# Attention phase: joining the per-batch pipelines of all four engine programs into one continuous tile pipeline

A Trainium2 kernel in raw Bass, reviewed for correctness before it was run.

## The reference

~~~python
import numpy as np
import jax
import jax.numpy as jnp
def _softmax(x, axis=-1):
    return jax.nn.softmax(x, axis=axis)
def _gelu(x):
    return jax.nn.gelu(x, approximate=True)
def _silu(x):
    return jax.nn.silu(x)
def _sigmoid(x):
    return jax.nn.sigmoid(x)
def _layernorm(x, axis=-1, eps=1e-05):
    m = jnp.mean(x, axis=axis, keepdims=True)
    v = jnp.var(x, axis=axis, keepdims=True)
    return (x - m) / jnp.sqrt(v + eps)
def _scatter_add(tgt, idx, src, axis=0):
    return tgt.at[idx].add(src)
def _segment_sum(src, seg, n):
    return jax.ops.segment_sum(src, seg, n)
kernel_name = 'mk_adaln_d1_jaxref_r4_43462e'
def setup_inputs(seed: int=0):
    np.random.seed(seed)
    _w = jnp.asarray
    def _L0_attn_setup():
        import jax, jax.numpy as jnp
        import numpy as np
        D_MODEL = 256
        N_HEADS = 16
        D_HEAD = D_MODEL // N_HEADS
        EPS = 1e-06
        B, N = (1, 512)
        def _phi(x):
            return jax.nn.elu(x) + 1.0
        def _split_heads(y, b, n):
            return y.reshape(b, n, N_HEADS, D_HEAD).transpose(0, 2, 1, 3)
        key = jax.random.key(seed)
        ks = jax.random.split(key, 10)
        s = 1.0 / np.sqrt(D_MODEL)
        return {'x': jax.random.normal(ks[0], (B, N, D_MODEL), dtype=jnp.float32), 'mask': jnp.tril(jnp.ones((N, N), dtype=bool)), 'Wq': jax.random.normal(ks[1], (D_MODEL, D_MODEL), dtype=jnp.float32) * s, 'bq': jax.random.normal(ks[2], (D_MODEL,), dtype=jnp.float32) * s, 'Wk': jax.random.normal(ks[3], (D_MODEL, D_MODEL), dtype=jnp.float32) * s, 'bk': jax.random.normal(ks[4], (D_MODEL,), dtype=jnp.float32) * s, 'Wv': jax.random.normal(ks[5], (D_MODEL, D_MODEL), dtype=jnp.float32) * s, 'bv': jax.random.normal(ks[6], (D_MODEL,), dtype=jnp.float32) * s, 'Wo': jax.random.normal(ks[7], (D_MODEL, D_MODEL), dtype=jnp.float32) * s, 'bo': jax.random.normal(ks[8], (D_MODEL,), dtype=jnp.float32) * s}
    _L0_attn_in = _L0_attn_setup()
    def _L0_ffn_setup():
        import jax, jax.numpy as jnp
        import numpy as np
        BLOCK = 16
        _GRID = jnp.array([0.0, 0.5, 1.0, 1.5, 2.0, 3.0, 4.0, 6.0], dtype=jnp.float32)
        _MID = jnp.array([0.25, 0.75, 1.25, 1.75, 2.5, 3.5, 5.0], dtype=jnp.float32)
        def fp4_quant_dequant(x):
            shape = x.shape
            xb = x.reshape(shape[:-1] + (shape[-1] // BLOCK, BLOCK))
            scale = jnp.max(jnp.abs(xb), axis=-1, keepdims=True) / 6.0
            scale = jnp.maximum(scale, jnp.float32(1e-12))
            xn = xb / scale
            idx = jnp.searchsorted(_MID, jnp.abs(xn))
            q = _GRID[idx] * jnp.sign(xn) * scale
            return q.reshape(shape)
        def fp4_linear(x, w):
            xq = fp4_quant_dequant(x)
            wq = fp4_quant_dequant(w)
            return jnp.einsum('bsk,nk->bsn', xq, wq)
        key = jax.random.key(seed)
        k1, k2, k3, k4 = jax.random.split(key, 4)
        H, I = (256, 704)
        x = jax.random.normal(k1, (4, 1024, H), dtype=jnp.float32)
        w_gate = jax.random.normal(k2, (I, H), dtype=jnp.float32) * 0.02
        w_up = jax.random.normal(k3, (I, H), dtype=jnp.float32) * 0.02
        w_down = jax.random.normal(k4, (H, I), dtype=jnp.float32) * 0.02
        return {'x': x, 'w_gate': w_gate, 'w_up': w_up, 'w_down': w_down}
    _L0_ffn_in = _L0_ffn_setup()
    _L0_c = _w((lambda *s: np.random.randn(*s).astype(np.float32) * 0.05)(4, 256))
    _L0_wmod = _w((lambda *s: np.random.randn(*s).astype(np.float32) * 0.05)(256, 6 * 256) * 256 ** (-0.5))
    _d = {'L0_attn_x': _L0_attn_in['x'], 'L0_attn_mask': _L0_attn_in['mask'], 'L0_attn_Wq': _L0_attn_in['Wq'], 'L0_attn_bq': _L0_attn_in['bq'], 'L0_attn_Wk': _L0_attn_in['Wk'], 'L0_attn_bk': _L0_attn_in['bk'], 'L0_attn_Wv': _L0_attn_in['Wv'], 'L0_attn_bv': _L0_attn_in['bv'], 'L0_attn_Wo': _L0_attn_in['Wo'], 'L0_attn_bo': _L0_attn_in['bo'], 'L0_ffn_w_gate': _L0_ffn_in['w_gate'], 'L0_ffn_w_up': _L0_ffn_in['w_up'], 'L0_ffn_w_down': _L0_ffn_in['w_down'], 'L0_c': _L0_c, 'L0_wmod': _L0_wmod}
    _x0 = _d['L0_attn_x']
    _d['L0_attn_x'] = jax.random.normal(jax.random.fold_in(jax.random.key(seed), 1), (4, 2048, 256), dtype=_x0.dtype)
    del _x0
    return _d
def reference(L0_attn_x, L0_attn_mask, L0_attn_Wq, L0_attn_bq, L0_attn_Wk, L0_attn_bk, L0_attn_Wv, L0_attn_bv, L0_attn_Wo, L0_attn_bo, L0_ffn_w_gate, L0_ffn_w_up, L0_ffn_w_down, L0_c, L0_wmod):
    def _L0_attn_ref(x, mask, Wq, bq, Wk, bk, Wv, bv, Wo, bo):
        import jax, jax.numpy as jnp
        import numpy as np
        D_MODEL = 256
        N_HEADS = 16
        D_HEAD = D_MODEL // N_HEADS
        EPS = 1e-06
        B, N = (1, 512)
        def _phi(x):
            return jax.nn.elu(x) + 1.0
        def _split_heads(y, b, n):
            return y.reshape(b, n, N_HEADS, D_HEAD).transpose(0, 2, 1, 3)
        b, n, _ = x.shape
        q = _phi(_split_heads(x @ Wq.T + bq, b, n))
        k = _phi(_split_heads(x @ Wk.T + bk, b, n))
        v = _split_heads(x @ Wv.T + bv, b, n)
        kv = jnp.einsum('bhnd,bhne->bhnde', k, v)
        kv_prefix = jnp.cumsum(kv, axis=2)
        k_prefix = jnp.cumsum(k, axis=2)
        numer = jnp.einsum('bhnd,bhnde->bhne', q, kv_prefix)
        denom = jnp.einsum('bhnd,bhnd->bhn', q, k_prefix)[..., None]
        out_heads = numer / (denom + EPS)
        merged = out_heads.transpose(0, 2, 1, 3).reshape(b, n, D_MODEL)
        return merged @ Wo.T + bo
    def _L0_ffn_ref(x, w_gate, w_up, w_down):
        import jax, jax.numpy as jnp
        import numpy as np
        BLOCK = 16
        _GRID = jnp.array([0.0, 0.5, 1.0, 1.5, 2.0, 3.0, 4.0, 6.0], dtype=jnp.float32)
        _MID = jnp.array([0.25, 0.75, 1.25, 1.75, 2.5, 3.5, 5.0], dtype=jnp.float32)
        def fp4_quant_dequant(x):
            shape = x.shape
            xb = x.reshape(shape[:-1] + (shape[-1] // BLOCK, BLOCK))
            scale = jnp.max(jnp.abs(xb), axis=-1, keepdims=True) / 6.0
            scale = jnp.maximum(scale, jnp.float32(1e-12))
            xn = xb / scale
            idx = jnp.searchsorted(_MID, jnp.abs(xn))
            q = _GRID[idx] * jnp.sign(xn) * scale
            return q.reshape(shape)
        def fp4_linear(x, w):
            xq = fp4_quant_dequant(x)
            wq = fp4_quant_dequant(w)
            return jnp.einsum('bsk,nk->bsn', xq, wq)
        gate = fp4_linear(x, w_gate)
        y = fp4_linear(x, w_up)
        h = jax.nn.silu(gate) * y
        return fp4_linear(h, w_down)
    x = L0_attn_x
    mod = (_silu(L0_c) @ L0_wmod).reshape(L0_c.shape[0], 6, 1, -1)
    sa, ca, ga, sb, cb, gb = (mod[:, 0], mod[:, 1], mod[:, 2], mod[:, 3], mod[:, 4], mod[:, 5])
    ga = (2 * (ga >= 0) - 1) * jnp.maximum(jnp.abs(ga), 0.25)
    gb = (2 * (gb >= 0) - 1) * jnp.maximum(jnp.abs(gb), 0.25)
    h = _layernorm(x, axis=-1) * (1 + ca) + sa
    x = x + ga * _L0_attn_ref(h, L0_attn_mask, L0_attn_Wq, L0_attn_bq, L0_attn_Wk, L0_attn_bk, L0_attn_Wv, L0_attn_bv, L0_attn_Wo, L0_attn_bo)
    h = _layernorm(x, axis=-1) * (1 + cb) + sb
    x = x + gb * _L0_ffn_ref(h, L0_ffn_w_gate, L0_ffn_w_up, L0_ffn_w_down)
    return x
_drawn_inputs = setup_inputs
def setup_inputs(seed=0):
    import zlib
    import numpy as np
    out = dict(_drawn_inputs(seed))
    spreads = {}
    factors = {'L0_attn_Wq': 8.0,
     'L0_attn_bq': 8.0,
     'L0_attn_Wk': 8.0,
     'L0_attn_bk': 8.0,
     'L0_attn_Wv': 3.402,
     'L0_attn_bv': 3.623,
     'L0_attn_bo': 3.772,
     'L0_ffn_w_gate': 7.947,
     'L0_ffn_w_up': 7.715,
     'L0_ffn_w_down': 7.681}
    for name, (base, spread) in spreads.items():
        noise = np.random.default_rng([zlib.crc32(name.encode()), seed]).standard_normal(out[name].shape)
        drawn = base * np.exp(spread * noise) if base else spread * noise
        out[name] = jnp.asarray(drawn.astype(out[name].dtype))
    for name, factor in factors.items():
        out[name] = (out[name] * factor).astype(out[name].dtype)
    return out
~~~

## The kernel before

This version passed the check below.

Parts that the change does not touch are left out, as marked.

~~~python
from contextlib import ExitStack
import concourse.bass as bass
from concourse import mybir
ALU = mybir.AluOpType
ACT = mybir.ActivationFunctionType
F32 = mybir.dt.float32
F32R = mybir.dt.float32r
AX_X = mybir.AxisListType.X
P = 128
D = 256
DC = D // P
HEADS, DH = 16, 16
HPC = HEADS // DC
VE = DH + 1
FF = 704
FC = (FF + P - 1) // P
FL = FF - (FC - 1) * P
BLK = 16
NB, SEQ = 4, 2048
TPB = SEQ // P
NT = NB * TPB
GT = 4
GW = GT * P
LN_EPS = 1e-5
ATT_EPS = 1e-6
SIX = 1.0 / 6.0
TINY = 1e-12
ROUND_K = float(2 ** 22 - 4)
ROUND_C = float(2 ** 22 + 4)
TIE = 1.0 + 2.0 ** -22
def adaln_block(nc, x, Wq, bq, Wk, bk, Wv, bv, Wo, bo, w_gate, w_up, w_down, c, wmod, out):
    x_tiles = x.rearrange("b (s p) d -> p (b s) d", p=P)
    out_tiles = out.rearrange("b (s p) d -> p (b s) d", p=P)
    with ExitStack() as both, ExitStack() as first:
        def keep(name, shape, stack=both):
            return stack.enter_context(nc.sbuf_tensor(name, shape, F32))
        X = keep("X", [P, NT, D])
# ... lines 38 to 65 left out
def prepare(nc, x_tiles, Wq, bq, Wk, bk, Wv, bv, Wo, bo, w_gate, w_up, w_down, c, wmod,
            X, wqkvT, woT, guT, wdT, sb_row, cb_row, gabo, bv_row, bqk, bqk1, bqkn, mod_f,
            ident, causal, headmask, mhalf):
    with ExitStack() as ctx:
        def sb(name, shape):
            return ctx.enter_context(nc.sbuf_tensor(name, shape, F32))
        def sem(name):
            return ctx.enter_context(nc.semaphore(name))
# ... lines 74 to 87 left out
        UW = FF
        NU = FC + DC
# ... lines 90 to 97 left out
        banks = ctx.enter_context(nc.psum_tensor("prep_banks", [P, 8, 512], F32))
# ... lines 99 to 172 left out
        def _(act):
            for ch in range(DC):
                act.dma_start(cT[:, ch, :], c[:, ch * P:(ch + 1) * P].rearrange("b p -> p b"),
                              allow_slow_non_contiguous=True).then_inc(in_small, 16)
            for j, b in enumerate((bq, bk)):
                act.dma_start(bqk[:, 2 * j:2 * j + 2], b.rearrange("(j p) -> p j", p=P),
                              allow_slow_non_contiguous=True).then_inc(in_small, 16)
            act.dma_start(brow[:, 0:D], bv.rearrange("(a d) -> a d", a=1)).then_inc(in_small, 16)
            act.dma_start(brow[:, D:2 * D], bo.rearrange("(a d) -> a d", a=1)).then_inc(in_small, 16)
# ... lines 182 to 199 left out
            for j in range(3):
                src = empty(("att", j))
                nc.scalar.activation(wqkvT[:, :, j * D:(j + 1) * D].rearrange("p k (r n) -> p r k n", r=2),
                                     src.rearrange("p (r k n) -> p r k n", r=2, k=2), ACT.Copy).then_inc(act_emptied, 1)
            src = empty(("att", 3))
            nc.scalar.activation(wo_stage[:].rearrange("p k (r n) -> p r k n", r=2),
                                 src.rearrange("p (r k n) -> p r k n", r=2, k=2), ACT.Copy).then_inc(act_emptied, 1)
            def empty_rows(bb):
                src = empty(("rows", bb, 0))
                nc.scalar.activation(ga[:, bb, :], src[:, 0:D], ACT.Copy)
                nc.scalar.activation(sb_row[:, bb, :], src[:, D:2 * D], ACT.Copy).then_inc(act_emptied, 1)
                src = empty(("rows", bb, 1))
                nc.scalar.activation(cb_row[:, bb, :], src[:, 0:D], ACT.Copy, bias=1.0)
                nc.scalar.activation(gb[:, bb, :], src[:, D:2 * D], ACT.Copy).then_inc(act_emptied, 1)
            for u in range(2, len(units)):
                absolute(u)
                if u - 2 < NB:
                    empty_rows(u - 2)
                if u - 2 == NB:
                    for pair in range(3):
                        src = empty(("wd", pair))
                        k = 2 * pair
                        if k + 2 < FC:
                            nc.scalar.activation(wd_stage[:, k:k + 2, :], src.rearrange("p (k n) -> p k n", k=2),
                                                 ACT.Copy).then_inc(act_emptied, 1)
                        else:
                            nc.scalar.activation(wd_stage[:, k, :], src[:, 0:D], ACT.Copy)
                            nc.scalar.activation(wd_stage[0:FL, k + 1, :], src[0:FL, D:2 * D],
                                                 ACT.Copy).then_inc(act_emptied, 1)
            for n, job in enumerate(jobs):
                if job[0] == "gu" and job[1] == "act":
# ... lines 231 to 233 left out
                    w = 512 if part == 0 else FF - 512
                    nc.scalar.activation(guT[:, kc, lo:lo + w], banks[:, n % 8, 0:w], ACT.Copy).then_inc(act_emptied, 1)
        @block.tensor
        def _(pe):
# ... lines 238 to 251 left out
            b = fill(("bias",))
            nc.tensor.matmul(b, ones[:], brow[:], start=True, stop=True).then_inc(filled, 1)
            pe.wait_ge(in_att, 16 * 4)
            for j in range(4):
# ... lines 256 to 290 left out
        def _(dve):
# ... lines 292 to 295 left out
            for u, w in enumerate(units):
# ... lines 297 to 302 left out
                nc.vector.tensor_reduce(amax[:, u, 0:n], blocks(w), axis=AX_X, op=ALU.max,
                                        apply_absolute_value=True).then_inc(absmax_ready, 1)
                dve.wait_ge(absmax_ready, u + 1)
                nc.vector.tensor_scalar(sclr[:, u, 0:n], amax[:, u, 0:n], SIX * TIE, TINY, ALU.mult, ALU.max).then_inc(scale_ready, 1)
# ... lines 307 to 309 left out
            def quantise(u):
                dve.wait_ge(a_ready, u + 1)
                dve.wait_ge(v_ready, u + 1)
                nc.vector.scalar_tensor_tensor(out=qs[:, u % 2, 0:width[u]], in0=qa[:, u % 2, 0:width[u]], scalar=ROUND_C,
                                               in1=qv[:, u % 2, 0:width[u]], op0=ALU.max, op1=ALU.add).then_inc(s_ready, 1)
                dve.wait_ge(s_ready, u + 1)
                nc.vector.scalar_tensor_tensor(out=qa[:, u % 2, 0:width[u]], in0=qa[:, u % 2, 0:width[u]], scalar=ROUND_C,
                                               in1=qs[:, u % 2, 0:width[u]], op0=ALU.max, op1=ALU.subtract).then_inc(q_ready, 1)
            def modulation_by_feature():
                b = empty(("modf",))
                src = b[:, 0:4 * NB].rearrange("p (j b) -> p b j", j=4)
                nc.vector.tensor_copy(mod_f[:, :, 0:2], src[:, :, 0:2])
                nc.vector.tensor_scalar(mod_f[:, :, 2:4], src[:, :, 2:4], 1.0, None, ALU.add).then_inc(dve_emptied, 1)
                b = empty(("bias",))
                nc.vector.tensor_copy(bv_row[:], b[:, 0:D])
# ... lines 325 to 328 left out
            def gain(n, g):
# ... lines 330 to 335 left out
                nc.vector.scalar_tensor_tensor(out=g[:].rearrange(flat), in0=gtmp[:, 0].rearrange(flat), scalar=-1.0,
                                               in1=gtmp[:, 1].rearrange(flat), op0=ALU.add, op1=ALU.mult).then_inc(guard, 1)
                dve.wait_ge(guard, 4 * n + 4)
            rows_read = emptied_at[index[("rows", NB - 1, 1)]]
# ... lines 340 to 369 left out
def attention(nc, X, wqkvT, woT, gabo, bv_row, bqk1, bqkn, mod_f, stats1,
              ident, causal, headmask, mhalf):
    with ExitStack() as ctx:
        def sb(name, shape, dtype=F32):
            return ctx.enter_context(nc.sbuf_tensor(name, shape, dtype))
        def psum(name, shape):
            return ctx.enter_context(nc.psum_tensor(name, shape, F32))
        def sem(name):
            return ctx.enter_context(nc.semaphore(name))
# ... lines 379 to 405 left out
        names = """ones_set bn_ready stats_ready ve_ready rstd_ready xn_ready xT_ready hT_ready qk_ready
            negative_ready exp_ready phi_ready high_ready low_ready qbdA_ready qbdB_ready v_ready2 vext_ready kt_ready ktok_ready
            scoreA_ready scoreB_ready maskA_ready copyB_ready maskB_ready numer_ready den_ready
            rden_ready merged_ready kv_ready state_ready mT_ready mergedT_ready y_ready xg_ready
            x1_ready bn1_ready mv1_ready stats1_ready""".split()
        S = {n: sem("att_" + n) for n in names}
        FRONT_JOBS = [[None] * 4, [None, "xT0", "xT1", None], ["q0", "q1", "k0", "k1"], ["v0", "v1", "kt0", "kt1"]]
        def job_banks(front_last):
            turn, n = {}, 0
            for t in range(TPB + 2):
                f = FRONT_JOBS[t % 4] if t < TPB and (t // 4 < 3 or front_last) else [None] * 4
                order = [f[0], "mT" if t >= 2 else None, f[1], f[2], "y" if t >= 2 else None, f[3]]
                for job in order:
                    if job:
                        turn[(job, t)] = n % 2
                        n += 1
            return turn
        BANKS = job_banks(True)
        LAST_BANKS = job_banks(False)
        def BANKS_OF(last_batch):
            return LAST_BANKS if last_batch else BANKS
        FIRST_BANKS = {job: n % 2 for n, job in enumerate(j for f in FRONT_JOBS for j in f if j)}
        def front_of(t, i, last):
            if t >= TPB or (last and t // 4 == 3):
                return None
            g = t // 4 + 1
            return dict(G=4 * i + g, par=g % 2, b=i + g // 4, tile=TPB * i + GT * g, first=False,
                        bank=lambda job: BANKS[(job, t)])
        spare = {}
        def phi_of(t):
            return phiT[:, (t // GT) % 2, :, (t % GT) * P:(t % GT + 1) * P]
        def phi_there(engine, G, t):
            if t % GT == 0:
                engine.wait_ge(S["phi_ready"], 4 * G + 4)
        def spread(compute, ch, part, t):
            source, target = ((phiH, qbdH), (phiL, qbdL))[part]
            return compute.tensor_tensor(target[:, ch], source[:, t % 2, ch, :].unsqueeze(1).broadcast_to([P, HPC, P]),
                                         headmask[:].unsqueeze(2).broadcast_to([P, HPC, P]), ALU.mult)
        def wait_apart(engine, semaphore, count):
            engine.wait_ge(semaphore, count)
            if not isinstance(count, int):
                engine.reg_alu(spare[engine], spare[engine], 0, ALU.add)
        FIRST = dict(G=0, par=0, b=0, tile=0, first=True, bank=lambda job: FIRST_BANKS[job])
        block = ctx.enter_context(nc.Block())
        @block.vector
        def _(dve):
# ... lines 452 to 454 left out
            def f_stats(f, half):
                for k in (2 * half, 2 * half + 1):
                    if not f["first"]:
                        wait_apart(dve, S["xn_ready"], f["G"])
                    nc.vector.bn_stats(bnst[:, k, :], X[:, f["tile"] + k, :]).then_inc(S["bn_ready"], 1)
            def f_aggregate(f):
                wait_apart(dve, S["bn_ready"], 4 * f["G"] + 4)
# ... lines 462 to 474 left out
            def f_phi(f, j):
                dve.wait_ge(S["qk_ready"], 4 * f["G"] + j + 1)
                dve.wait_ge(S["exp_ready"], 4 * f["G"] + j + 1)
                nc.vector.scalar_tensor_tensor(out=phiT[:, f["par"], j, :], in0=work_ps[:, f["bank"](("q0", "q1", "k0", "k1")[j]), :],
                                               scalar=bqk1[:, j:j + 1], in1=ex[:, j % 2, :],
                                               op0=ALU.add, op1=ALU.max).then_inc(S["phi_ready"], 1)
            def f_values(f, j):
                dve.wait_ge(S["v_ready2"], 2 * f["G"] + j + 1)
                if f["first"]:
                    dve.wait_ge(S["ones_set"], 1)
                for k in range(2):
                    last = nc.vector.tensor_tensor(
                        vext[:, f["par"], 2 * j + k, :, 0:DH],
                        work_ps[:, f["bank"](f"v{j}"), k * D:(k + 1) * D].rearrange("p (h e) -> p h e", e=DH),
                        bv_row[:].rearrange("p (h e) -> p h e", e=DH), ALU.add)
                last.then_inc(S["vext_ready"], 1)
            def split(G, T, t):
                phi_there(dve, G, t)
                dve.wait_ge(S["high_ready"], T + 1)
                nc.vector.tensor_tensor(phiL[:, t % 2], phi_of(t), phiH[:, t % 2], ALU.subtract).then_inc(S["low_ready"], 1)
                spread(nc.vector, 0, 0, t)
            def slot(i, t, last_batch):
                T = TPB * i + t
                f = front_of(t, i, last_batch)
                s = t % 4
                if t == 0:
                    nc.vector.memset(state[:, 0], 0.0).then_inc(S["state_ready"], 1)
                if t < TPB:
                    dve.wait_ge(S["scoreA_ready"], T + 1)
                    nc.vector.tensor_tensor(sT[:, t % 2, 0:HPC], score_ps[:, 0:HPC], causal[:].unsqueeze(1).broadcast_to([P, 8, P]), ALU.mult).then_inc(S["maskA_ready"], 1)
                if f:
                    if s == 0: f_stats(f, 0)
                    if s == 1: f_norm(f)
                    if s == 2: f_phi(f, 0)
                    if s == 3: f_values(f, 0)
                more = t < TPB - 1 or (t == TPB - 1 and not last_batch)
                if more:
                    split(4 * i + (t + 1) // GT, T + 1, t + 1)
                cur = 1 <= t <= TPB
                if cur:
                    q = (t - 1) % 2
                    dve.wait_ge(S["numer_ready"], T)
                    nc.vector.tensor_scalar(den[:, q, :], numer[:, :, DH], ATT_EPS, None, ALU.add).then_inc(S["den_ready"], 1)
                if f:
                    if s == 0: f_stats(f, 1)
                    if s == 2: f_phi(f, 1)
                    if s == 3: f_values(f, 1)
                if cur:
                    dve.wait_ge(S["den_ready"], T)
                    nc.vector.reciprocal(rden[:, q, :], den[:, q, :]).then_inc(S["rden_ready"], 1)
                if more:
                    dve.wait_ge(S["low_ready"], T + 2)
                    spread(nc.vector, 0, 1, t + 1).then_inc(S["qbdA_ready"], 1)
                if f:
                    if s == 0: f_aggregate(f)
                    if s == 2: f_phi(f, 2)
                if cur:
                    if t < TPB:
                        dve.wait_ge(S["kv_ready"], (TPB - 1) * i + t)
                        for ch in range(DC):
                            last = nc.vector.tensor_tensor(state[:, t % 2, ch], state_sum[:, ch],
                                                           headmask[:].unsqueeze(2).broadcast_to([P, HPC, VE]), ALU.mult)
                        last.then_inc(S["state_ready"], 1)
                    dve.wait_ge(S["rden_ready"], T)
                    nc.vector.tensor_tensor(merged[:, q, :].rearrange("p (h e) -> p h e", e=DH), numer[:, :, 0:DH],
                                            rden[:, q, :].unsqueeze(2).broadcast_to([P, HEADS, DH]), ALU.mult).then_inc(S["merged_ready"], 1)
                if t >= 2:
                    dve.wait_ge(S["y_ready"], T - 1)
                    dve.wait_ge(S["xg_ready"], T - 1)
                    nc.vector.tensor_tensor(X[:, T - 2, :], work_ps[:, BANKS_OF(last_batch)[("y", t)], 0:D], X[:, T - 2, :],
                                            ALU.add).then_inc(S["x1_ready"], 1)
                if f and s == 2:
                    f_phi(f, 3)
                if t >= 2:
                    u = (t - 2) % GT
                    wait_apart(dve, S["x1_ready"], T - 1)
                    nc.vector.bn_stats(bnst1[:, u, :], X[:, T - 2, :]).then_inc(S["bn1_ready"], 1)
                    if u == GT - 1:
# ... lines 553 to 564 left out
                f_phi(f, j)
            split(0, 0, 0)
            dve.wait_ge(S["low_ready"], 1)
            spread(nc.vector, 0, 1, 0).then_inc(S["qbdA_ready"], 1)
            f_values(f, 0)
            f_values(f, 1)
            with dve.Fori(0, NB - 1) as i:
                for t in range(TPB + 2):
                    slot(i, t, False)
            for t in range(TPB + 2):
                slot(NB - 1, t, True)
        @block.gpsimd
        def _(pool):
            spare[pool] = pool.alloc_register("pool_spare")
            pool.reg_mov(spare[pool], 0)
            def f_rstd(f):
                wait_apart(pool, S["stats_ready"], f["G"] + 1)
                if not f["first"]:
                    pool.wait_ge(S["xn_ready"], f["G"])
                nc.gpsimd.tensor_scalar(var_eps[:], mv[:, :, 1], 1.0, LN_EPS, ALU.mult, ALU.add).then_inc(S["ve_ready"], 1)
                pool.wait_ge(S["ve_ready"], f["G"] + 1)
                nc.gpsimd.tensor_tensor(rstd[:], var_eps[:], mhalf[:, 0:GT], ALU.pow).then_inc(S["rstd_ready"], 1)
            def spread_both(T, t):
                pool.wait_ge(S["high_ready"], T + 1)
                spread(nc.gpsimd, 1, 0, t)
                pool.wait_ge(S["low_ready"], T + 1)
                spread(nc.gpsimd, 1, 1, t).then_inc(S["qbdB_ready"], 1)
            def slot(i, t, last_batch):
                T = TPB * i + t
                f = front_of(t, i, last_batch)
                s = t % 4
                if t < TPB:
                    wait_apart(pool, S["copyB_ready"], T + 1)
                    b = sT[:, t % 2, HPC:HEADS]
                    nc.gpsimd.affine_select(out=b, in_=b, compare_op=ALU.is_ge, fill=0.0, base=0,
                                            pattern=[[0, 8], [1, P]], channel_multiplier=-1).then_inc(S["maskB_ready"], 1)
                    if t % 4 == 0:
                        pool.wait_ge(S["xn_ready"], 4 * i + t // 4 + 1)
                    nc.gpsimd.tensor_tensor(X[:, T, :], X[:, T, :], gabo[:, i, :], ALU.add).then_inc(S["xg_ready"], 1)
                    if not (last_batch and t == TPB - 1):
                        spread_both(T + 1, t + 1)
                if f:
                    if s == 0: f_rstd(f)
            f = FIRST
            f_rstd(f)
            spread_both(0, 0)
            with pool.Fori(0, NB - 1) as i:
                for t in range(TPB):
                    slot(i, t, False)
            for t in range(TPB):
                slot(NB - 1, t, True)
        @block.scalar
        def _(act):
            nc.scalar.preload_act_table(ACT.Exp)
            def f_modulate(f, ch):
                act.wait_ge(S["xT_ready"], 2 * f["G"] + ch + 1)
                if not f["first"]:
                    act.wait_ge(S["v_ready2"], 2 * f["G"])
                m = mod_now[:, f["par"], :]
                nc.scalar.activation(hT[:, ch, :], work_ps[:, f["bank"](f"xT{ch}"), :], ACT.Identity,
                                     scale=m[:, 2 + ch:3 + ch], bias=m[:, ch:ch + 1]).then_inc(S["hT_ready"], 1)
            def f_negative(f, j):
                act.wait_ge(S["qk_ready"], 4 * f["G"] + j + 1)
                if not f["first"] or j >= 2:
                    act.wait_ge(S["phi_ready"], 4 * f["G"] - 1 + j)
                nc.scalar.activation(ex[:, j % 2, :], work_ps[:, f["bank"](("q0", "q1", "k0", "k1")[j]), :], ACT.Relu,
                                     scale=-1.0, bias=bqkn[:, j:j + 1]).then_inc(S["negative_ready"], 1)
# ... lines 632 to 634 left out
            def high(G, T, t):
                phi_there(act, G, t)
                if not isinstance(T, int) or T >= 2:
                    act.wait_ge(S["scoreB_ready"], T - 1)
                nc.scalar.activation(phiH[:, t % 2], phi_of(t), ACT.Copy).then_inc(S["high_ready"], 1)
            def f_keys(f, j):
                act.wait_ge(S["kt_ready"], 2 * f["G"] + j + 1)
                nc.scalar.activation(ktok[:, f["par"], 2 * j:2 * j + 2, :],
                                     work_ps[:, f["bank"](f"kt{j}"), :].rearrange("p (t d) -> p t d", t=2),
                                     ACT.Copy).then_inc(S["ktok_ready"], 1)
            def slot(i, t, last_batch):
                T = TPB * i + t
                f = front_of(t, i, last_batch)
                s = t % 4
                if f and s == 2:
                    f_negative(f, 0)
                if t < TPB - 1 or (t == TPB - 1 and not last_batch):
                    high(4 * i + (t + 1) // GT, T + 1, t + 1)
                if t < TPB:
                    act.wait_ge(S["scoreB_ready"], T + 1)
                    nc.scalar.activation(sT[:, t % 2, HPC:HEADS].rearrange("p h n -> p (h n)"),
                                         score_ps[:, HPC:HEADS].rearrange("p h n -> p (h n)"), ACT.Copy).then_inc(S["copyB_ready"], 1)
                if f and s == 2:
                    f_exp(f, 0)
                if t >= 2:
                    act.wait_ge(S["mT_ready"], T - 1)
                    nc.scalar.activation(mergedT[:, t % 2].rearrange("p c n -> p (c n)"),
                                         work_ps[:, BANKS_OF(last_batch)[("mT", t)], 0:D], ACT.Copy).then_inc(S["mergedT_ready"], 1)
                if f:
                    if s == 1:
                        f_modulate(f, 0)
                        f_modulate(f, 1)
                    if s == 2:
                        for j in (1, 2, 3):
# ... lines 669 to 676 left out
            for j in range(4):
                f_negative(f, j)
                f_exp(f, j)
            high(0, 0, 0)
            f_keys(f, 0)
            f_keys(f, 1)
            with act.Fori(0, NB - 1) as i:
                for t in range(TPB + 2):
                    slot(i, t, False)
            for t in range(TPB + 2):
                slot(NB - 1, t, True)
        @block.tensor
        def _(pe):
            emptied = [None, None]
            def take(bank, until):
                if emptied[bank] is not None:
                    pe.wait_ge(*emptied[bank])
                emptied[bank] = until
                return work_ps[:, bank, :]
            def f_job(f, job):
                G, par = f["G"], f["par"]
# ... lines 698 to 723 left out
                else:
                    j = int(job[2])
                    b = take(bank, (S["ktok_ready"], 2 * G + j + 1))
                    pe.wait_ge(S["phi_ready"], 4 * G + 4)
                    for k in range(2):
                        for ch in range(DC):
# ... lines 730 to 732 left out
            def scores(t, ch):
                products = ((phiH, qbdH), (phiH, qbdL), (phiL, qbdH))
                for half in range(2):
                    heads = slice(HPC * ch + 4 * half, HPC * ch + 4 * half + 4)
                    for n, (keys, queries) in enumerate(products):
                        last = nc.tensor.matmul(score_ps[:, heads, :].rearrange("p h n -> p (h n)"), keys[:, t % 2, 2 + ch, :],
                                                queries[:, ch, 4 * half:4 * half + 4, :].rearrange("p h n -> p (h n)"),
                                                start=(n == 0), stop=(n == len(products) - 1))
                return last
            def slot(i, t, last_batch):
                T = TPB * i + t
                f = front_of(t, i, last_batch)
                jobs = FRONT_JOBS[t % 4] if f else [None] * 4
                if t < TPB:
                    if t % 4 == 0:
                        G = 4 * i + t // 4
                        pe.wait_ge(S["phi_ready"], 4 * G + 4)
                    if t >= 1:
                        pe.wait_ge(S["maskA_ready"], T)
                    pe.wait_ge(S["qbdA_ready"], T + 1)
                    scores(t, 0).then_inc(S["scoreA_ready"], 1)
                if jobs[0]:
                    f_job(f, jobs[0])
                if t < TPB:
                    if t >= 1:
                        pe.wait_ge(S["copyB_ready"], T)
                    pe.wait_ge(S["qbdB_ready"], T + 1)
                    scores(t, 1).then_inc(S["scoreB_ready"], 1)
                if t >= 2:
                    b = take(BANKS_OF(last_batch)[("mT", t)], (S["mergedT_ready"], T - 1))
                    pe.wait_ge(S["merged_ready"], T - 1)
                    for ch in range(DC):
                        last = nc.tensor.transpose(b[:, ch * P:(ch + 1) * P], merged[:, t % 2, ch * P:(ch + 1) * P], ident[:])
                    last.then_inc(S["mT_ready"], 1)
                if 1 <= t <= TPB:
                    u = t - 1
                    par, k = (u // 4) % 2, u % 4
                    pe.wait_ge(S["state_ready"], T)
                    if u % 4 == 0:
                        pe.wait_ge(S["vext_ready"], 8 * i + 2 * (u // 4) + 2)
                        pe.wait_ge(S["ktok_ready"], 8 * i + 2 * (u // 4) + 2)
# ... lines 774 to 780 left out
                    for h in range(HEADS):
                        if h == HPC:
                            pe.wait_ge(S["maskB_ready"], T)
                        last = nc.tensor.matmul(numer[:, h, :], sT[:, u % 2, h, :], vext[:, par, k, h, :],
                                                start=False, stop=(h == HEADS - 1), skip_group_check=True)
                    last.then_inc(S["numer_ready"], 1)
                for job in jobs[1:3]:
                    if job:
                        f_job(f, job)
                if 1 <= t < TPB:
                    u = t - 1
                    par, k = (u // 4) % 2, u % 4
                    for ch in range(DC):
                        last = nc.tensor.matmul(state_sum[:, ch].rearrange("p h e -> p (h e)"), ktok[:, par, k, ch * P:(ch + 1) * P],
                                                vext[:, par, k, HPC * ch:HPC * (ch + 1), :].rearrange("p h e -> p (h e)"),
                                                start=(u == 0 and ch == 0), stop=(u == TPB - 2 and ch == 1), skip_group_check=True)
                    last.then_inc(S["kv_ready"], 1)
                if t >= 2:
                    b = take(BANKS_OF(last_batch)[("y", t)], (S["x1_ready"], T - 1))
                    pe.wait_ge(S["mergedT_ready"], T - 1)
                    for ch in range(DC):
                        last = nc.tensor.matmul(b[:, 0:D], mergedT[:, t % 2, ch, :], woT[:, ch, i, :],
                                                start=(ch == 0), stop=(ch == DC - 1))
                    last.then_inc(S["y_ready"], 1)
                if jobs[3]:
                    f_job(f, jobs[3])
            def drain():
                for bank in range(2):
                    if emptied[bank] is not None:
                        pe.wait_ge(*emptied[bank])
                        emptied[bank] = None
            for jobs in FRONT_JOBS:
                for job in jobs:
                    if job:
                        f_job(FIRST, job)
            drain()
            with pe.Fori(0, NB - 1) as i:
                for t in range(TPB + 2):
                    slot(i, t, False)
                drain()
            for t in range(TPB + 2):
                slot(NB - 1, t, True)
def ffn(nc, X, guT, wdT, sb_row, cb_row, stats1, ident, mhalf, out_tiles):
    with ExitStack() as ctx:
        def sb(name, shape, dtype=F32):
            return ctx.enter_context(nc.sbuf_tensor(name, shape, dtype))
        def psum(name, shape):
            return ctx.enter_context(nc.psum_tensor(name, shape, F32))
        def sem(name):
            return ctx.enter_context(nc.semaphore(name))
        NX, NH = D // BLK, FF // BLK
        FA = 4
# ... lines 833 to 862 left out
        S = {n: sem("f_" + n + "_ready") for n in names}
        stored = [sem(f"f_stored{k}") for k in range(4)]
        FIRST, LAST = -6, NT + 4
        LOOP = (8, 56)
        def steps(engine, slot):
            for T in range(FIRST, LOOP[0]):
                slot(T, T % 4)
# ... lines 870 to 874 left out
        def there(T, ahead):
            return not isinstance(T, int) or 0 <= T + ahead < NT
        def after(engine, name, count):
            if not isinstance(count, int) or count > 0:
                engine.wait_ge(S[name], count)
        block = ctx.enter_context(nc.Block())
        @block.vector
        def _(dve):
            dve.wait_ge(S["guH"], 1)
            nc.vector.tensor_tensor(guL[:], guT[:], guH[:], ALU.subtract).then_inc(S["guL"], 1)
            def slot(T, t):
                if there(T, -4):
                    after(dve, "y", T - 3)
                    if not isinstance(T, int) or T >= 8:
                        dve.wait_ge(stored[t], 16 * ((T - 4) // 4))
                    nc.vector.tensor_tensor(outb[:, t, :], y_ps, X[:, T - 4, :], ALU.add).then_inc(S["out"], 1)
                cur = there(T, 0)
                if cur:
# ... lines 893 to 898 left out
                if there(T, 3):
                    u = (t + 3) % 4
                    after(dve, "h2", T + 4)
                    nc.vector.tensor_reduce(xmax[:, u, :], blocks(h2[:, u, :]), axis=AX_X, op=ALU.max,
                                            apply_absolute_value=True).then_inc(S["xmax"], 1)
                if cur:
                    after(dve, "h", T + 1)
                    nc.vector.tensor_reduce(hmax[:, t, :], blocks(h[:, t % 2, :]), axis=AX_X, op=ALU.max,
                                            apply_absolute_value=True).then_inc(S["hmax"], 1)
                if there(T, 3):
                    after(dve, "xmax", T + 4)
# ... lines 910 to 921 left out
                if there(T, -1):
# ... lines 923 to 925 left out
                    nc.vector.scalar_tensor_tensor(out=hs[:], in0=ha[:, p, :], scalar=ROUND_C, in1=hv[:, p, :],
                                                   op0=ALU.max, op1=ALU.add).then_inc(S["hs"], 1)
                if there(T, 2):
                    x = t % 2
                    after(dve, "xa", T + 3)
                    after(dve, "xqn", T + 2)
                    nc.vector.scalar_tensor_tensor(out=xs[:], in0=xa[:, x, :], scalar=ROUND_C, in1=xv[:, x, :],
                                                   op0=ALU.max, op1=ALU.add).then_inc(S["xs"], 1)
                if there(T, -1):
                    after(dve, "hs", T)
# ... lines 936 to 943 left out
        def _(pool):
            nc.gpsimd.tensor_scalar(var_eps[:], stats1[:, :, 1], 1.0, LN_EPS, ALU.mult, ALU.add).then_inc(S["ve"], 1)
            nc.gpsimd.tensor_scalar(nmean[:], stats1[:, :, 0], -1.0, 0.0, ALU.mult, ALU.add).then_inc(S["nm"], 1)
            pool.wait_ge(S["ve"], 1)
            nc.gpsimd.tensor_tensor(rstd[:], var_eps[:], mhalf[:], ALU.pow).then_inc(S["rstd"], 1)
            pool.wait_ge(S["rstd"], 1)
            pool.wait_ge(S["nm"], 1)
            nc.gpsimd.tensor_tensor(nmr[:], nmean[:], rstd[:], ALU.mult).then_inc(S["nmr"], 1)
            def slot(T, t):
                if there(T, -2):
                    p = t % 2
# ... lines 955 to 963 left out
                if there(T, 5):
# ... lines 965 to 969 left out
                    after(pool, "xv", T + 2)
                    nc.gpsimd.tensor_tensor(h2[:, (t + 5) % 4, :], xc[:, x, :], sb_row[:, batch, :], ALU.add).then_inc(S["h2"], 1)
                if there(T, 0):
                    after(pool, "hr", T + 1)
# ... lines 974 to 984 left out
        def _(act):
            nc.scalar.preload_act_table(ACT.Silu)
            nc.scalar.activation(guH[:], guT[:], ACT.Copy).then_inc(S["guH"], 1)
            act.wait_ge(S["nmr"], 1)
            def slot(T, t):
                if there(T, 0):
                    after(act, "gu", T + 1)
                    after(act, "hv", T - 1)
                    nc.scalar.activation(h[:, t % 2, :], gate_up(t % 2)[:, 0:FF], ACT.Silu).then_inc(S["sg"], 1)
                if there(T, -2):
                    after(act, "hTa", T - 1)
                    after(act, "y", T - 3)
                    nc.scalar.activation(hqT[:, t % 2, 0:FA, :].rearrange("p c n -> p (c n)"), hTa_ps, ACT.Copy).then_inc(S["hqTa"], 1)
                    after(act, "hTb", T - 1)
                    b = hTb_ps[(t + 1) % 2]
                    nc.scalar.activation(hqT[:, t % 2, FA, :], b[:, 0:P], ACT.Copy)
                    nc.scalar.activation(hqT[0:FL, t % 2, FC - 1, :], b[0:FL, P:2 * P], ACT.Copy).then_inc(S["hqTb"], 1)
                if there(T, 1):
                    after(act, "xT", T + 2)
                    after(act, "gu", T)
                    nc.scalar.activation(xqTH[:, (t + 1) % 2], xT_ps[(t + 1) % 2], ACT.Copy).then_inc(S["xTH"], 1)
                if there(T, 6):
                    after(act, "xc", T + 5)
# ... lines 1008 to 1020 left out
        def _(pe):
            def slot(T, t):
                if there(T, 0):
                    p = t % 2
# ... lines 1025 to 1066 left out
        def _(sp):
            def slot(T, t):
                if there(T, -4):
                    sp.wait_ge(S["out"], T - 3)
# ... lines 1071 to 1074 left out
_INS = ['L0_attn_x', 'L0_attn_Wq', 'L0_attn_bq', 'L0_attn_Wk', 'L0_attn_bk', 'L0_attn_Wv', 'L0_attn_bv', 'L0_attn_Wo',
        'L0_attn_bo', 'L0_ffn_w_gate', 'L0_ffn_w_up', 'L0_ffn_w_down', 'L0_c', 'L0_wmod']
def kernel(**inputs):
# ... lines 1078 to 1083 left out
    for name in _INS:
        a = _np.ascontiguousarray(inputs[name])
        arrays[f"in_{name}_dram"] = a
        args.append(nc.dram_tensor(f"in_{name}_dram", a.shape, _mybir.dt.from_np(a.dtype), kind="ExternalInput").ap())
    out = nc.dram_tensor("out_0_dram", inputs['L0_attn_x'].shape, _mybir.dt.float32, kind="ExternalOutput").ap()
# ... lines 1089 to 1092 left out
~~~

## The change

The attention loop used to run 18 slots per batch, so the two-slot tail of one batch (transpose, output projection, residual) never overlapped the head of the next. The change makes the loop body cover slots 2 to 17, where slots 16 and 17 are also tiles 0 and 1 of the next batch. Two leading slots run before the loop, and the last batch is unrolled without new tiles after it. Each slot is gated by `is_tile`, work-bank turns come from one `job_banks(last)`, a shared `run` drives each engine, and a PE wait that other waits already cover is dropped.

~~~diff
--- before.py
+++ after.py
@@ -409,29 +409,38 @@
             rden_ready merged_ready kv_ready state_ready mT_ready mergedT_ready y_ready xg_ready
             x1_ready bn1_ready mv1_ready stats1_ready""".split()
         S = {n: sem("att_" + n) for n in names}
         FRONT_JOBS = [[None] * 4, [None, "xT0", "xT1", None], ["q0", "q1", "k0", "k1"], ["v0", "v1", "kt0", "kt1"]]
-        def job_banks(front_last):
-            turn, n = {}, 0
-            for t in range(TPB + 2):
-                f = FRONT_JOBS[t % 4] if t < TPB and (t // 4 < 3 or front_last) else [None] * 4
-                order = [f[0], "mT" if t >= 2 else None, f[1], f[2], "y" if t >= 2 else None, f[3]]
-                for job in order:
+        LEAD = 2
+        def is_tile(t, last):
+            return t < TPB or not last
+        def job_banks(last):
+            turn, n = {("xT0", 1): 0, ("xT1", 1): 1}, 0
+            for t in range(LEAD, TPB + LEAD):
+                f = FRONT_JOBS[t % 4] if not (last and t // 4 >= 3) else [None] * 4
+                for job in [f[0], "mT", f[1], f[2], "y", f[3]]:
                     if job:
                         turn[(job, t)] = n % 2
                         n += 1
             return turn
-        BANKS = job_banks(True)
-        LAST_BANKS = job_banks(False)
-        def BANKS_OF(last_batch):
-            return LAST_BANKS if last_batch else BANKS
+        BANKS = {last: job_banks(last) for last in (False, True)}
+        def run(engine, slot, at_turn=lambda: None):
+            for t in range(LEAD):
+                slot(0, t, False)
+            at_turn()
+            with engine.Fori(0, NB - 1) as i:
+                for t in range(LEAD, TPB + LEAD):
+                    slot(i, t, False)
+                at_turn()
+            for t in range(LEAD, TPB + LEAD):
+                slot(NB - 1, t, True)
         FIRST_BANKS = {job: n % 2 for n, job in enumerate(j for f in FRONT_JOBS for j in f if j)}
         def front_of(t, i, last):
-            if t >= TPB or (last and t // 4 == 3):
+            if last and t // 4 >= 3:
                 return None
             g = t // 4 + 1
             return dict(G=4 * i + g, par=g % 2, b=i + g // 4, tile=TPB * i + GT * g, first=False,
-                        bank=lambda job: BANKS[(job, t)])
+                        bank=lambda job: BANKS[last][(job, t)])
         spare = {}
         def phi_of(t):
             return phiT[:, (t // GT) % 2, :, (t % GT) * P:(t % GT + 1) * P]
         def phi_there(engine, G, t):
@@ -492,26 +501,27 @@
                 phi_there(dve, G, t)
                 dve.wait_ge(S["high_ready"], T + 1)
                 nc.vector.tensor_tensor(phiL[:, t % 2], phi_of(t), phiH[:, t % 2], ALU.subtract).then_inc(S["low_ready"], 1)
                 spread(nc.vector, 0, 0, t)
-            def slot(i, t, last_batch):
+            def slot(i, t, is_last):
                 T = TPB * i + t
-                f = front_of(t, i, last_batch)
+                f = front_of(t, i, is_last)
                 s = t % 4
-                if t == 0:
+                tile = is_tile(t, is_last)
+                if tile and t % TPB == 0:
                     nc.vector.memset(state[:, 0], 0.0).then_inc(S["state_ready"], 1)
-                if t < TPB:
+                if tile:
                     dve.wait_ge(S["scoreA_ready"], T + 1)
                     nc.vector.tensor_tensor(sT[:, t % 2, 0:HPC], score_ps[:, 0:HPC], causal[:].unsqueeze(1).broadcast_to([P, 8, P]), ALU.mult).then_inc(S["maskA_ready"], 1)
                 if f:
                     if s == 0: f_stats(f, 0)
                     if s == 1: f_norm(f)
                     if s == 2: f_phi(f, 0)
                     if s == 3: f_values(f, 0)
-                more = t < TPB - 1 or (t == TPB - 1 and not last_batch)
+                more = is_tile(t + 1, is_last)
                 if more:
                     split(4 * i + (t + 1) // GT, T + 1, t + 1)
-                cur = 1 <= t <= TPB
+                cur = t >= 1 and is_tile(t - 1, is_last)
                 if cur:
                     q = (t - 1) % 2
                     dve.wait_ge(S["numer_ready"], T)
                     nc.vector.tensor_scalar(den[:, q, :], numer[:, :, DH], ATT_EPS, None, ALU.add).then_inc(S["den_ready"], 1)
@@ -528,10 +538,10 @@
                 if f:
                     if s == 0: f_aggregate(f)
                     if s == 2: f_phi(f, 2)
                 if cur:
-                    if t < TPB:
-                        dve.wait_ge(S["kv_ready"], (TPB - 1) * i + t)
+                    if tile and t % TPB != 0:
+                        dve.wait_ge(S["kv_ready"], (TPB - 1) * (i + t // TPB) + t % TPB)
                         for ch in range(DC):
                             last = nc.vector.tensor_tensor(state[:, t % 2, ch], state_sum[:, ch],
                                                            headmask[:].unsqueeze(2).broadcast_to([P, HPC, VE]), ALU.mult)
                         last.then_inc(S["state_ready"], 1)
@@ -540,9 +550,9 @@
                                             rden[:, q, :].unsqueeze(2).broadcast_to([P, HEADS, DH]), ALU.mult).then_inc(S["merged_ready"], 1)
                 if t >= 2:
                     dve.wait_ge(S["y_ready"], T - 1)
                     dve.wait_ge(S["xg_ready"], T - 1)
-                    nc.vector.tensor_tensor(X[:, T - 2, :], work_ps[:, BANKS_OF(last_batch)[("y", t)], 0:D], X[:, T - 2, :],
+                    nc.vector.tensor_tensor(X[:, T - 2, :], work_ps[:, BANKS[is_last][("y", t)], 0:D], X[:, T - 2, :],
                                             ALU.add).then_inc(S["x1_ready"], 1)
                 if f and s == 2:
                     f_phi(f, 3)
                 if t >= 2:
@@ -567,13 +577,9 @@
             dve.wait_ge(S["low_ready"], 1)
             spread(nc.vector, 0, 1, 0).then_inc(S["qbdA_ready"], 1)
             f_values(f, 0)
             f_values(f, 1)
-            with dve.Fori(0, NB - 1) as i:
-                for t in range(TPB + 2):
-                    slot(i, t, False)
-            for t in range(TPB + 2):
-                slot(NB - 1, t, True)
+            run(dve, slot)
         @block.gpsimd
         def _(pool):
             spare[pool] = pool.alloc_register("pool_spare")
             pool.reg_mov(spare[pool], 0)
@@ -588,32 +594,28 @@
                 pool.wait_ge(S["high_ready"], T + 1)
                 spread(nc.gpsimd, 1, 0, t)
                 pool.wait_ge(S["low_ready"], T + 1)
                 spread(nc.gpsimd, 1, 1, t).then_inc(S["qbdB_ready"], 1)
-            def slot(i, t, last_batch):
+            def slot(i, t, is_last):
                 T = TPB * i + t
-                f = front_of(t, i, last_batch)
+                f = front_of(t, i, is_last)
                 s = t % 4
-                if t < TPB:
+                if is_tile(t, is_last):
                     wait_apart(pool, S["copyB_ready"], T + 1)
                     b = sT[:, t % 2, HPC:HEADS]
                     nc.gpsimd.affine_select(out=b, in_=b, compare_op=ALU.is_ge, fill=0.0, base=0,
                                             pattern=[[0, 8], [1, P]], channel_multiplier=-1).then_inc(S["maskB_ready"], 1)
                     if t % 4 == 0:
                         pool.wait_ge(S["xn_ready"], 4 * i + t // 4 + 1)
-                    nc.gpsimd.tensor_tensor(X[:, T, :], X[:, T, :], gabo[:, i, :], ALU.add).then_inc(S["xg_ready"], 1)
-                    if not (last_batch and t == TPB - 1):
+                    nc.gpsimd.tensor_tensor(X[:, T, :], X[:, T, :], gabo[:, i + t // TPB, :], ALU.add).then_inc(S["xg_ready"], 1)
+                    if is_tile(t + 1, is_last):
                         spread_both(T + 1, t + 1)
                 if f:
                     if s == 0: f_rstd(f)
             f = FIRST
             f_rstd(f)
             spread_both(0, 0)
-            with pool.Fori(0, NB - 1) as i:
-                for t in range(TPB):
-                    slot(i, t, False)
-            for t in range(TPB):
-                slot(NB - 1, t, True)
+            run(pool, slot)
         @block.scalar
         def _(act):
             nc.scalar.preload_act_table(ACT.Exp)
             def f_modulate(f, ch):
@@ -641,26 +643,26 @@
                 act.wait_ge(S["kt_ready"], 2 * f["G"] + j + 1)
                 nc.scalar.activation(ktok[:, f["par"], 2 * j:2 * j + 2, :],
                                      work_ps[:, f["bank"](f"kt{j}"), :].rearrange("p (t d) -> p t d", t=2),
                                      ACT.Copy).then_inc(S["ktok_ready"], 1)
-            def slot(i, t, last_batch):
+            def slot(i, t, is_last):
                 T = TPB * i + t
-                f = front_of(t, i, last_batch)
+                f = front_of(t, i, is_last)
                 s = t % 4
                 if f and s == 2:
                     f_negative(f, 0)
-                if t < TPB - 1 or (t == TPB - 1 and not last_batch):
+                if is_tile(t + 1, is_last):
                     high(4 * i + (t + 1) // GT, T + 1, t + 1)
-                if t < TPB:
+                if is_tile(t, is_last):
                     act.wait_ge(S["scoreB_ready"], T + 1)
                     nc.scalar.activation(sT[:, t % 2, HPC:HEADS].rearrange("p h n -> p (h n)"),
                                          score_ps[:, HPC:HEADS].rearrange("p h n -> p (h n)"), ACT.Copy).then_inc(S["copyB_ready"], 1)
                 if f and s == 2:
                     f_exp(f, 0)
                 if t >= 2:
                     act.wait_ge(S["mT_ready"], T - 1)
                     nc.scalar.activation(mergedT[:, t % 2].rearrange("p c n -> p (c n)"),
-                                         work_ps[:, BANKS_OF(last_batch)[("mT", t)], 0:D], ACT.Copy).then_inc(S["mergedT_ready"], 1)
+                                         work_ps[:, BANKS[is_last][("mT", t)], 0:D], ACT.Copy).then_inc(S["mergedT_ready"], 1)
                 if f:
                     if s == 1:
                         f_modulate(f, 0)
                         f_modulate(f, 1)
@@ -679,13 +681,9 @@
                 f_exp(f, j)
             high(0, 0, 0)
             f_keys(f, 0)
             f_keys(f, 1)
-            with act.Fori(0, NB - 1) as i:
-                for t in range(TPB + 2):
-                    slot(i, t, False)
-            for t in range(TPB + 2):
-                slot(NB - 1, t, True)
+            run(act, slot)
         @block.tensor
         def _(pe):
             emptied = [None, None]
             def take(bank, until):
@@ -738,34 +736,32 @@
                         last = nc.tensor.matmul(score_ps[:, heads, :].rearrange("p h n -> p (h n)"), keys[:, t % 2, 2 + ch, :],
                                                 queries[:, ch, 4 * half:4 * half + 4, :].rearrange("p h n -> p (h n)"),
                                                 start=(n == 0), stop=(n == len(products) - 1))
                 return last
-            def slot(i, t, last_batch):
+            def slot(i, t, is_last):
                 T = TPB * i + t
-                f = front_of(t, i, last_batch)
+                f = front_of(t, i, is_last)
                 jobs = FRONT_JOBS[t % 4] if f else [None] * 4
-                if t < TPB:
-                    if t % 4 == 0:
-                        G = 4 * i + t // 4
-                        pe.wait_ge(S["phi_ready"], 4 * G + 4)
+                tile = is_tile(t, is_last)
+                if tile:
                     if t >= 1:
                         pe.wait_ge(S["maskA_ready"], T)
                     pe.wait_ge(S["qbdA_ready"], T + 1)
                     scores(t, 0).then_inc(S["scoreA_ready"], 1)
                 if jobs[0]:
                     f_job(f, jobs[0])
-                if t < TPB:
+                if tile:
                     if t >= 1:
                         pe.wait_ge(S["copyB_ready"], T)
                     pe.wait_ge(S["qbdB_ready"], T + 1)
                     scores(t, 1).then_inc(S["scoreB_ready"], 1)
                 if t >= 2:
-                    b = take(BANKS_OF(last_batch)[("mT", t)], (S["mergedT_ready"], T - 1))
+                    b = take(BANKS[is_last][("mT", t)], (S["mergedT_ready"], T - 1))
                     pe.wait_ge(S["merged_ready"], T - 1)
                     for ch in range(DC):
                         last = nc.tensor.transpose(b[:, ch * P:(ch + 1) * P], merged[:, t % 2, ch * P:(ch + 1) * P], ident[:])
                     last.then_inc(S["mT_ready"], 1)
-                if 1 <= t <= TPB:
+                if t >= 1 and is_tile(t - 1, is_last):
                     u = t - 1
                     par, k = (u // 4) % 2, u % 4
                     pe.wait_ge(S["state_ready"], T)
                     if u % 4 == 0:
@@ -786,18 +782,18 @@
                     last.then_inc(S["numer_ready"], 1)
                 for job in jobs[1:3]:
                     if job:
                         f_job(f, job)
-                if 1 <= t < TPB:
+                if tile and t % TPB != 0:
                     u = t - 1
                     par, k = (u // 4) % 2, u % 4
                     for ch in range(DC):
                         last = nc.tensor.matmul(state_sum[:, ch].rearrange("p h e -> p (h e)"), ktok[:, par, k, ch * P:(ch + 1) * P],
                                                 vext[:, par, k, HPC * ch:HPC * (ch + 1), :].rearrange("p h e -> p (h e)"),
-                                                start=(u == 0 and ch == 0), stop=(u == TPB - 2 and ch == 1), skip_group_check=True)
+                                                start=(u % TPB == 0 and ch == 0), stop=(u % TPB == TPB - 2 and ch == 1), skip_group_check=True)
                     last.then_inc(S["kv_ready"], 1)
                 if t >= 2:
-                    b = take(BANKS_OF(last_batch)[("y", t)], (S["x1_ready"], T - 1))
+                    b = take(BANKS[is_last][("y", t)], (S["x1_ready"], T - 1))
                     pe.wait_ge(S["mergedT_ready"], T - 1)
                     for ch in range(DC):
                         last = nc.tensor.matmul(b[:, 0:D], mergedT[:, t % 2, ch, :], woT[:, ch, i, :],
                                                 start=(ch == 0), stop=(ch == DC - 1))
@@ -812,15 +808,9 @@
             for jobs in FRONT_JOBS:
                 for job in jobs:
                     if job:
                         f_job(FIRST, job)
-            drain()
-            with pe.Fori(0, NB - 1) as i:
-                for t in range(TPB + 2):
-                    slot(i, t, False)
-                drain()
-            for t in range(TPB + 2):
-                slot(NB - 1, t, True)
+            run(pe, slot, drain)
 def ffn(nc, X, guT, wdT, sb_row, cb_row, stats1, ident, mhalf, out_tiles):
     with ExitStack() as ctx:
         def sb(name, shape, dtype=F32):
             return ctx.enter_context(nc.sbuf_tensor(name, shape, dtype))
~~~

## The check

The check is the build for the chip, then a run in the instruction-level simulator with its race detector on. The run must end, and the outputs must be finite and agree with the reference within bounds. The ways it can end:

A. it passes
B. a data race: two accesses to the same memory (SBUF, PSUM or DRAM) that nothing orders, a PSUM bank conflict among them
C. a semaphore race: a wait that different increments can meet, or an increment or clear that is not ordered with a wait and can change what the wait sees
D. deadlock or hang: instructions wait on each other for ever, whether the build finds the cycle, the simulator stops, or the run times out
E. NaN or inf turns up in an output or on the way
F. wrong values: finite, but they differ from the reference by more than the check allows
G. a read of memory that was never written or still holds another tile's data, or an access out of bounds
H. the build refuses the kernel: no space, an operand or instruction that the hardware rules do not allow, or a check of the builder such as low-precision accumulation
I. the chip stops the program with an error

## The review, before the run

**Trip structure.** `run` issues slots 0 and 1 with i=0, then t=2..17 for i=0..2, then t=2..17 for batch 3 with `is_last`. T = 16i+t covers 0..65 once each, and tiles exist for T ≤ 63. `is_tile(t, True)` is false at t=16 and 17. `more`, `spread_both` and `high` use `is_tile(t + 1, ...)`, so they stop at t=15 of the last batch.

**Front groups.** At t=16 and 17, `front_of` gives g=5, G=4i+5, par=1, b=i+1, tile=16i+20. The next trip at t=2 and 3 gives g=1, G=4(i+1)+1, par=1, the same tile and the same batch. Stats and norm in one trip and q/k/v in the next therefore concern one group. The largest values are b=3 and tile 52+3=55, inside X.

**State and `state_ready` (least trusted).** The memset of `state[:, 0]` now runs at t=16, while tile 15 is still being finished.
- The last PE reader of `state[:, 0]` is tile 14, in slot 15. DVE waits `numer_ready` ≥ T in slot 15, so the memset follows that read.
- Tile 15 reads `state[:, 1]`. That is next written in slot 17 after `kv_ready`, which PE raises after tile 15's numerator.
- There are 1+15 increments per batch. PE's wait for T in slot 16 needs 16i+16, which is slot 15's update. The memset's early increment comes from the same in-order engine.

**`state_sum` and `kv_ready`.** PE skips t=16 and restarts at t=17 with `start=(u % TPB == 0 and ch == 0)`, u=16. DVE's last read of the old sum is in slot 15. PE waited for its `state_ready` in slot 16, so neither a race nor a bank conflict arises. DVE's count at t=17 is 15(i+1)+1, which matches 15 increments per batch. The last batch ends at u=14 with `stop`.

**Work banks.** Jobs per slot from t=2 are 6, 6, 2, 4, all even, so each trip starts at bank 0. Slot 17 gives mT 0, xT0 1, xT1 0, y 1, as in slot 5. The lead's xT0/xT1 use banks 0 and 1, after FIRST's kt0/kt1 on 0 and 1, and `take` still holds those waits. `drain` runs after the lead and at the end of each body, so clearing `emptied` is sound. Its waits (`hT_ready`, `x1_ready`) depend on no later PE work.

**The removed PE wait on `phi_ready`.** The `kt` job already waits `4 * G + 4` one slot before the group's first tile, and FIRST does so for G=0. `qbdA_ready` also follows DVE's own `phi_there` wait.

**Scores, sT, numer.** Slot 16 waits `maskA_ready` and `copyB_ready` ≥ T as any middle slot does. `sT[:, t % 2]` is refilled only after the numerator two tiles back. `numer` is rewritten only after `merged_ready` ≥ T-1.

**phiT, vext, ktok.** Slot 18 and slot 2 agree in parity: (18//4)%2 = 0 and 18%4 = 2. At u=16 the vext wait is 8i+10, which equals 2(4i+4)+2. The buffers of group G-2 have their last reader in slot 4(g-1), before the rewrite in slots +2 and +3.

**X and gabo.** Pool waits `xn_ready` ≥ 4i+5 at t=16 before it changes X, and adds `gabo[:, i + t // TPB, :]`. `woT[:, ch, i, :]` serves tile T-2, still batch i for t=2..17. `xg_ready` and `x1_ready` count one per tile.

**Deadlock.** Slots 16 and 17 have the same cross-engine order as slots 4 and 5. They differ in the memset, the skipped state update at t=16 and the batch index, among other things. The lead's drain needs ACT's modulation, which needs xT and DVE's norm, both issued earlier.

**Build.** Index expressions of the form i+1 and counts of the form k·(i+c)+d were already used through `b` and `4 * G + 4`. All four visible uses of `BANKS_OF` are replaced. The memset has no pending register wait in front of it. The omitted lines could hold a stale name, but nothing shown suggests one.

**Numerics.** The arithmetic is unchanged.

Chances: A 89%, B 3%, C 1%, D 3%, E 0.5%, F 2%, G 0.5%, H 1%, I 0%.

Forecast: A

## The result

The version passed the check.

## Why

The version passed the build and the simulator run with the race detector on. No run with a part left out is shown, so what follows is the reading that fits that pass. The version before also passed, and most of the slot text is the same code reached with t = 16 and 17.

**State reset inside a live pipeline.** The reset is now `if tile and t % TPB == 0`, so in slot 16 DVE clears `state[:, 0]` while tile 15 is unfinished.
- Tile 14's numerator is the last use of that half in the old batch. DVE already waited `S["numer_ready"], T` in slot 15.
- `state_ready` rises 16 times per batch: one memset and updates for t = 1 to 15. PE in slot 16 waits for 16i+16, the slot 15 update. In slot 17 it waits for 16i+17, the memset.
- Had the gate stayed `t == 0`, the count would stop at 16 at the first turn. In slot 17 PE waits for 17 before the numerator. DVE's next state update stands after its `numer_ready` wait for that numerator. Neither could move.

**The running sum.** PE skips the sum at t = 16 and restarts it with `start=(u % TPB == 0 and ch == 0)` at u = 16. DVE last read the old sum in slot 15, and PE's slot 16 wait on `state_ready` follows that read. With `u == 0` kept, only the lead would start a group. Later batches would then add to the old sum and give finite wrong values.

**`kv_ready`.** Each batch gives 15 increments. At t = 17 the wait `(TPB - 1) * (i + t // TPB) + t % TPB` is 15i+16, which PE's slot 17 sum supplies. The old form `(TPB - 1) * i + t` would ask for 15i+17. In DVE's order that wait stands before slot 17's residual add. In PE's order the missing increment stands after the `drain` that waits for that add. This would be a deadlock.

**Work banks across the back edge.** The body hands out 6, 6, 2 and 4 jobs in a repeating pattern, 72 in all. That is even, so the alternation carries over the turn to bank 0, where `job_banks` starts each trip. Slot 17's `y` lies in bank 1, and the next trip's first `mT` takes bank 1 too. `at_turn()`, which is `drain` on PE, waits for `x1_ready` before the turn. `mT` also waits for `merged_ready`, but DVE raises that before the residual add. Without the drain nothing shown would order that add with the overwrite.

**Groups across the back edge.** At t = 16 and 17 `front_of` gives G = 4i+5, par 1, batch i+1, tile 16i+20. The next trip's t = 2 and 3 give the same four values. `T` names each tile once, and `is_tile` stops new tiles after 63.

**Batch-indexed operands.** Pool adds `gabo[:, i + t // TPB, :]` because it works on tile T. PE keeps `woT[:, ch, i, :]` because it works on tile T-2. Using i alone in the first would give two tiles of each loop trip the wrong batch's row.

**The dropped `phi_ready` wait.** The `kt` jobs, earlier in PE's own order, wait `4 * G + 4` for the same group. `FIRST` does so for group 0.

The evidence does not settle which redundant waits are needed, nor what the left-out lines contribute, such as the opening of the `numer` group. None of the slips above was run. No timing is shown.

## On a chip

No chip run is shown, so hardware timing and any gain from the overlap are open (not run). The PSUM skill page says two engines on one bank and quadrant at once raise an error and can corrupt data; the waits shown order the reuses traced here, but the accesses in left-out lines were not traced. The same page says written-bits persist from earlier kernels, and the matmuls that open the `numer` group, on which that depends, are in lines left out.

## The review in hindsight

The forecast was right. The deciding step was the section marked least trusted: it counted 1+15 increments of `state_ready` per batch, matched PE's waits in slot 16, and tied the early memset to DVE's own `numer_ready` wait in slot 15. The `kv_ready` count at t=17 and the bank parity over the body closed the other two likely failures.

Three remarks, none of which affected the result. "The largest values are b=3 and tile 52+3=55" is right for the wrapped slots, which that paragraph is about; the last batch's g=3 front reaches tiles 60 to 63, still inside the 64 tiles of X. Clearing `emptied` was judged sound because `drain` runs after the lead and at the end of each body, but the review did not name the reuses the drain protects, among them `y` in bank 1 against the next trip's first `mT`. "The memset has no pending register wait in front of it" was stated without a quoted line; the printed code agrees, since the last DVE instruction shown in slot 15 is `bn_stats`, but the end of DVE's `slot` is in left-out lines.

## What to carry to other kernels

When a per-batch pipeline is joined into one continuous loop, recount every semaphore at the seam, because a formula in the slot number that was right inside a batch may be off by one after a skipped update. Check that each reset (memset, accumulation start) still occurs once per batch and follows the last read of the old contents on the other engines. Check that buffer turns agree at both ends of the loop body and that the last user before the back edge is waited for. Decide for each batch-indexed operand whether the instruction works on the current tile or a delayed one.
